# A change to a kernel

A Trainium2 kernel in raw Bass. Each change is traced through the code before it is run; then its result is given, and at the end why.

## The inputs

From the reference program:

~~~python
kernel_name = 'mk_adj_resnorm_d2_adj_r2_c49436'
_drawn_inputs = setup_inputs
def setup_inputs(seed: int=0):
    np.random.seed(seed)
    _w = jnp.asarray
    def _rec_inputs():
        import jax
        import jax.numpy as jnp
        _gk = jax.random.key(seed)
        x = -0.0005207 + 1.001 * jax.random.normal(jax.random.fold_in(_gk, 1), (4096, 128), jnp.float32)
        _w = (1.0 + jnp.arange(4096, dtype=jnp.float32)) ** (-0.5)
        _w = _w / _w.mean()
        _pij = jnp.clip(0.000488281 * _w[:, None] * _w[None, :], 0.0, 1.0)
        _a = jax.random.uniform(jax.random.fold_in(_gk, 2), (4096, 4096)) < _pij
        adj = _a.astype(jnp.int32)
        return (x, adj)
    x, adj = _rec_inputs()
    def _L0_gnn_setup():
        import jax, jax.numpy as jnp
        import numpy as np
        THETA = 0.5
        ALPHA = 0.2
        NEG_INF = -9000000000000000.0
        key = jax.random.key(seed)
        k1, k2, k3, k4, k5 = jax.random.split(key, 5)
        N, F_IN, F_OUT = (4096, 128, 128)
        h = jax.random.normal(k1, (N, F_IN), dtype=jnp.float32)
        adj = jax.random.randint(k2, (N, N), 0, 2, dtype=jnp.int32)
        cv_values = jax.random.uniform(k3, (N,), dtype=jnp.float32)
        g = 1.414
        bw = g * np.sqrt(6.0 / (F_IN + F_OUT))
        W = jax.random.uniform(k4, (F_IN, F_OUT), dtype=jnp.float32, minval=-bw, maxval=bw)
        ba = g * np.sqrt(6.0 / (2 * F_OUT + 1))
        a = jax.random.uniform(k5, (2 * F_OUT, 1), dtype=jnp.float32, minval=-ba, maxval=ba)
        return {'h': h, 'adj': adj, 'cv_values': cv_values, 'W': W, 'a': a}
    _L0_gnn_all = _L0_gnn_setup()
    _L0_gnn_in = {k: v for k, v in _L0_gnn_all.items() if k in ('cv_values', 'W', 'a')}
    del _L0_gnn_all
    def _L1_gnn_setup():
        import jax, jax.numpy as jnp
        import numpy as np
        N, D, H = (4096, 128, 128)
        KEEP_RATIO = 0.5
        TEMP = 1.0
        COS_EPS = 0.0001
        NEG = -9000000000000000.0
        def _cos_normalize(x):
            n = jnp.linalg.norm(x, axis=-1, keepdims=True)
            return x / jnp.maximum(n, COS_EPS)
        key = jax.random.key(seed)
        k1, k2, k3, k4 = jax.random.split(key, 4)
        features = jax.random.normal(k1, (N, D), dtype=jnp.float32)
        adj = jax.random.randint(k2, (N, N), 0, 2, dtype=jnp.int32)
        Wq = jax.random.normal(k3, (H, D), dtype=jnp.float32) * 0.001
        Wk = jax.random.normal(k4, (H, D), dtype=jnp.float32) * 0.001
        return {'features': features, 'adj': adj, 'Wq': Wq, 'Wk': Wk}
    _L1_gnn_all = _L1_gnn_setup()
    _L1_gnn_in = {k: v for k, v in _L1_gnn_all.items() if k in ('Wq', 'Wk')}
    del _L1_gnn_all
    return {'x': x, 'adj': adj, 'L0_gnn_cv_values': _L0_gnn_in['cv_values'], 'L0_gnn_W': _L0_gnn_in['W'], 'L0_gnn_a': _L0_gnn_in['a'], 'L1_gnn_Wq': _L1_gnn_in['Wq'], 'L1_gnn_Wk': _L1_gnn_in['Wk']}
def setup_inputs(seed=0):
    import zlib
    import numpy as np
    out = dict(_drawn_inputs(seed))
    spreads = {}
    factors = {}
    for name, (base, spread) in spreads.items():
        noise = np.random.default_rng([zlib.crc32(name.encode()), seed]).standard_normal(out[name].shape)
        drawn = base * np.exp(spread * noise) if base else spread * noise
        out[name] = jnp.asarray(drawn.astype(out[name].dtype))
    for name, factor in factors.items():
        out[name] = (out[name] * factor).astype(out[name].dtype)
    return out
~~~

## The kernel

This version passes the check below. Parts that the changes do not touch are left out, as marked.

~~~python
import concourse.bass as bass
from concourse import mybir
from contextlib import ExitStack
P = 128
ROWS = 512
SUBS = ROWS // P
CHUNK = 1024
THETA = 0.5
ALPHA = 0.2
NEG_INF = -9e15
EPS = 1e-5
COS_EPS = 1e-4
KEEP = 0.5
SPREAD = 60.0
ONE8 = 56
QK_SCALE = 16.0
# ... lines 17 to 19 left out
RSQRT_BITS = float(0x5F3759DF)
# ... lines 21 to 23 left out
        self.engine, self.sem, self.per, self.n, self.base = engine, sem, per, 0, 0
    def begin(self, turn):
        self.base, self.n = turn * self.per, 0
    def step(self, ins):
        ins.then_inc(self.sem, 1)
        self.n += 1
        assert self.n <= self.per
    def wait(self):
        self.engine.wait_ge(self.sem, self.base + self.n)
    def link(self, ins):
        self.step(ins)
        self.wait()
    def end(self):
        assert self.n == self.per, self.n
def build(nc, x, adj, cv, W, a, Wq, Wk, out, spread=SPREAD):
    fp32, fp16, i32, u8, f8 = (mybir.dt.float32, mybir.dt.float16, mybir.dt.int32, mybir.dt.uint8,
                               mybir.dt.float8e4)
    ALU = mybir.AluOpType
    ACT = mybir.ActivationFunctionType
    AX = mybir.AxisListType.X
    N = x.shape[0]
    NT = N // P
    NB = N // ROWS
    QC = N // CHUNK
    UN = NT // 2
    UC = CHUNK // (2 * P)
    assert QC % 2 == 0 and NB % 2 == 0
    F1_DONE = NT // 4 + NT // 2 + 5
# ... lines 52 to 58 stand in the diff
            return ctx.enter_context(nc.sbuf_tensor(name, shape, dt))
        def pb(name, shape, dt):
            return ctx.enter_context(nc.psum_tensor(name, shape, dt))
        def sem(name):
            return ctx.enter_context(nc.semaphore(name))
        XN = sb("x_rows", [P, NT, P], fp32)
        WH = sb("wh", [P, NT, P + 2], fp32)
# ... lines 66 to 74 stand in the diff
        H = sb("h", [P, SUBS, P], fp32)
        MN = sb("h_neg", [P, SUBS, P], fp32)
# ... lines 77 to 80 left out
        SQ = sb("squares", [P, 2 * SUBS, P], fp32)
        DG = sb("diagonals", [P, 2 * SUBS, P], fp32)
        NR = sb("norms", [P, 3, 2 * SUBS], fp32)
        ident = sb("ident", [P, P], fp32)
        neg16 = sb("neg16", [P, P], fp16)
# ... lines 86 to 92 left out
        BD = sb("col_factors", [P, 3, NT], fp32)
# ... lines 94 to 100 left out
        SC = sb("exp_scales", [P, 4], fp32)
        FLAG = sb("flag", [P, 1], i32)
        PB = sb("p_shift", [P, 1], fp32)
        S4 = sb("small", [P, 4, SUBS], fp32)
        MV = sb("mean_var", [P, 3, SUBS], fp32)
        BS = sb("bn", [P, SUBS, 6], fp32)
        RS = sb("rstd", [P, 3, SUBS], fp32)
        XT = QK[:, 0:2, :].bitcast(fp32).rearrange("p a b -> p (a b)")
        T = pb("t_banks", [P, 2, 2, ROWS], fp32)
        X = pb("x_banks", [P, 4, ROWS], fp32)
        R = WORK[:, 0:2, :]
        WM = WORK[:, 2:6, :]
        def tiles(ap):
            return ap.rearrange("p (c f) -> p c f", f=P)
# ... lines 115 to 124 stand in the diff
                self.os_ready = sem(f"os_ready{tag}")
                self.h_psum = sem(f"h_psum{tag}")
                self.h_split = sem(f"h_split{tag}")
                self.ex_ready = sem(f"ex_ready{tag}")
                self.x1_ready = sem(f"x1_ready{tag}")
                self.x1t_psum = sem(f"x1t_psum{tag}")
                self.x1t_ready = sem(f"x1t_ready{tag}")
                self.qk_psum = sem(f"qk_psum{tag}")
                self.sq_ready = sem(f"sq_ready{tag}")
                self.diag_ready = sem(f"diag_ready{tag}")
                self.qkt_psum = sem(f"qkt_psum{tag}")
                self.qk_done = sem(f"qk_done{tag}")
# ... lines 137 to 142 stand in the diff
        def fin_act_x1t(act, f, e):
            act.wait_ge(f.x1t_psum, e + 1)
            nc.scalar.copy(X1T[:, :], E0).then_inc(f.x1t_ready, 1)
        def fin_act_squares(act, f, e):
            act.wait_ge(f.qk_psum, e + 1)
            rows = X[:, 1:3, :].rearrange("p a n -> p (a n)")
            nc.scalar.copy(QKR[:, :, :].rearrange("p c f -> p (c f)"), rows)
            nc.scalar.activation(SQ[:, :, :].rearrange("p c f -> p (c f)"), rows, ACT.Square).then_inc(f.sq_ready, 1)
        def fin_pe_x1t(pe, f, e):
            pe.wait_ge(f.x1_ready, e + 1)
            for c in range(SUBS):
                last = nc.tensor.transpose(E0[:, c * P:(c + 1) * P], Y[:, c, :], ident[:, :])
            last.then_inc(f.x1t_psum, 1)
        def fin_pe_qk(pe, f, e):
            pe.wait_ge(f.x1t_ready, e + 1)
            for c in range(SUBS):
                last = nc.tensor.matmul(X[:, 1 + c // 2, c % 2 * 2 * P:(c % 2 + 1) * 2 * P],
                                        X1T[:, c * P:(c + 1) * P], WT[:, 1:3, :].rearrange("p k n -> p (k n)"),
                                        start=True, stop=True)
            last.then_inc(f.qk_psum, 1)
        def fin_pe_qkt(pe, f, e):
            pe.wait_ge(f.diag_ready, e + 1)
            for c in range(SUBS):
                for w in range(2):
                    last = nc.tensor.matmul(X[:, 1 + w, c * P:(c + 1) * P], QKR[:, 2 * c + w, :], DG[:, 2 * c + w, :],
                                            start=True, stop=True)
            last.then_inc(f.qkt_psum, 1)
        def fin_dve_x1(dve, f, e, ch):
            ch.begin(e)
            dve.wait_ge(f.ex_ready, e + 1)
# ... lines 173 to 222 stand in the diff
            last.then_inc(f.diag_ready, 1)
        def fin_dve_split(dve, f, e, ch):
# ... lines 225 to 231 stand in the diff
        h_chain = sem("h_chain")
        with nc.Block() as block:
            @block.sync
            def _(sp):
                sp.dma_start(XN[:, :, :], x.rearrange("(t p) f -> p t f", p=P)).then_inc(x_in, 16)
                sp.dma_start(WX[:, 0:P], W).then_inc(w_in, 16)
                sp.dma_start(WL[:, 0, :], Wq).then_inc(w_in, 16)
                sp.dma_start(WL[:, 1, :], Wk).then_inc(w_in, 16)
                with nc.allow_non_contiguous_dma(reason="two short vectors, once"):
                    sp.dma_start(A2[:, :], a.rearrange("(k p) o -> p (k o)", p=P)).then_inc(a_in, 16)
                    sp.dma_start(G[:, 0, :], cv.rearrange("(t p) -> p t", p=P)).then_inc(cv_in, 16)
                def load(b, q):
                    src = adj[bass.ds(b * ROWS, ROWS), q * CHUNK:(q + 1) * CHUNK]
                    sp.dma_start(STAGE[:, q % 2, :].rearrange("p (c j) -> p c j", j=CHUNK),
                                 src.rearrange("(c p) j -> p c j", p=P)).then_inc(adj_in[q % 2], 16)
                def chunks(b, first):
                    for q in range(QC):
                        if not (first and q < 2):
                            sp.wait_ge(t_ready, (b * QC + q - 1) * UC)
                        load(b, q)
# ... lines 252 to 287 left out
            def _(act):
                for k in range(NT // 4):
                    act.wait_ge(pe_setup, 1 + k)
                    nc.scalar.copy(XT[:, k * ROWS:(k + 1) * ROWS], T[:, k // 2 % 2, k % 2, :]).then_inc(act_setup, 1)
                act.wait_ge(dve_setup, 5 + NT // 2)
                nc.scalar.activation(BD[:, 0, :], WH[:, :, P + 1], ACT.Exp, bias=SH[:, 0:1],
                                     scale=SC[:, 0:1]).then_inc(act_setup, 1)
                nc.scalar.activation(BD[:, 2, :], WH[:, :, P + 1], ACT.Exp, bias=SH[:, 1:2],
                                     scale=SC[:, 1:2]).then_inc(act_setup, 1)
                nc.scalar.activation(G[:, 1, :], G[:, 0, :], ACT.Exp, scale=SC[:, 3:4]).then_inc(act_setup, 1)
                for k in range(NB):
                    act.wait_ge(pe_setup, F1_DONE + 1 + k)
                    nc.scalar.activation(RB[:, k * ROWS:(k + 1) * ROWS], T[:, k // 2 % 2, k % 2, :], ACT.Exp,
# ... lines 301 to 360 stand in the diff
                def link(ins):
                    own[0] += 1
                    ins.then_inc(dve_chain, 1)
                    dve.wait_ge(dve_chain, own[0])
# ... lines 365 to 369 left out
                nc.vector.tensor_scalar(WA1[:, :], ones[:, :], WX[:, P:P + 1], None, ALU.mult).then_inc(dve_setup, 1)
# ... lines 371 to 397 left out
                nc.vector.tensor_scalar(SH[:, 0:2], SC[:, 0:2], SG[:, 1:2], -1.0, ALU.mult, ALU.mult)
                nc.vector.tensor_tensor(SH[:, 2:3], SC[:, 2:3], SG[:, 1:2], ALU.mult).then_inc(dve_setup, 1)
                dve.wait_ge(pe_setup, F1_DONE)
                link(nc.vector.tensor_reduce(MWH[:, :], X[:, 2, :].rearrange("p (t f) -> p f t", f=P), AX, ALU.add))
# ... lines 402 to 408 stand in the diff
                    if not (first and u < 4):
                        dve.wait_ge(pv_done, g - 3)
# ... lines 411 to 420 stand in the diff
                def head(e):
                    hc.begin(e)
# ... lines 423 to 463 stand in the diff
                pe.wait_ge(consts, 2)
                for k in range(NT // 4):
# ... lines 466 to 502 left out
                def transposes(b, u, first):
                    g = b * UN + u
                    q = u // UC
# ... lines 506 to 512 stand in the diff
                            last = nc.tensor.transpose(T[:, u % 2, h, c * P:(c + 1) * P],
                                                       STAGE[:, q % 2, j0:j0 + P].bitcast(fp32), ident[:, :])
                    last.then_inc(t_ready, 1)
                def sums(b, u, first):
                    if u == 0 and not first:
                        pe.wait_ge(fin.os_ready, b)
                    pe.wait_ge(w_ready, b * UN + u + 1)
                    for h in range(2):
                        jt = 2 * u + h
# ... lines 522 to 524 left out
                def head(e):
                    pe.wait_ge(fin.os_ready, e + 1)
# ... lines 527 to 529 left out
                    for c in range(SUBS):
# ... lines 531 to 559 stand in the diff
        f2_diag, f2_psum, f2_copied = sem("f2_diag"), sem("f2_psum"), sem("f2_copied")
        att_ready, p_ready, pt_psum, pt_copied = sem("att_ready"), sem("p_ready"), sem("pt_psum"), sem("pt_copied")
        hp_psum, hp_read = sem("hp_psum"), sem("hp_read")
        wide_chain, tile_chain = sem("wide_chain"), sem("tile_chain")
# ... lines 564 to 567 left out
        with nc.Block() as block:
            @block.sync
            def _(sp):
                wide = sp.value_load(FLAG[0:1, 0:1], min_val=0, max_val=1)
                with sp.If(wide > 0):
                    with sp.Fori(0, NB) as e:
                        for c in range(SUBS):
                            sp.wait_ge(rows_free, e * SUBS + c + 1)
                            sp.dma_start(AR, adj[bass.ds(e * ROWS + c * P, P), :]).then_inc(rows_in, 16)
# ... lines 577 to 595 left out
            def _(dve):
# ... lines 597 to 600 left out
                with dve.If(wide > 0):
# ... lines 602 to 609 left out
                    with dve.Fori(0, NB) as e:
# ... lines 611 to 633 left out
                        nc.vector.tensor_scalar(MN[:, :, :].rearrange("p c f -> p (c f)"),
# ... lines 635 to 643 stand in the diff
                with pool.If(wide > 0):
                    with pool.Fori(0, NB) as e:
                        pool.dma_start(XN[:, bass.ds(e * SUBS, SUBS), :],
                                       x[bass.ds(e * ROWS, ROWS), :].rearrange("(c p) f -> p c f", p=P))\
                            .then_inc(wide_in, 16)
                        pool.wait_ge(wide_in, 16 * (e + 1))
            @block.tensor
            def _(pe):
                wide = pe.value_load(FLAG[0:1, 0:1], min_val=0, max_val=1)
                with pe.If(wide > 0):
# ... lines 654 to 659 left out
                    with pe.Fori(0, NB) as e:
                        for c in range(SUBS):
# ... lines 662 to 672 left out
                            for j in range(NT):
                                last = nc.tensor.matmul(X[:, 3, 0:P], PT[:, j * P:(j + 1) * P], WH[:, j, 0:P],
                                                        start=(j == 0), stop=(j == NT - 1))
                            last.then_inc(hp_psum, 1)
# ... lines 677 to 711 stand in the diff
                    g = b * UN + u
                    act.wait_ge(s_ready, g + 1)
                    if not (first and u < 2):
                        act.wait_ge(split_done, g - 1)
                    nc.scalar.activation(P32[:, u % 2, :], T[:, u % 2, :, :].rearrange("p h i -> p (h i)"), ACT.Exp,
                                         scale=1.0 / (QK_SCALE * QK_SCALE), bias=PB[:, 0:1]).then_inc(exp_done, 1)
                def copy_out(e, k):
                    act.wait_ge(pv2_done, (e + 1) * UN)
                    nc.scalar.copy(OS[:, :], X[:, k, :]).then_inc(os2_ready, 1)
                def pair(bb, first):
                    for k in range(2):
# ... lines 723 to 729 stand in the diff
                    pair(bb, False)
                copy_out(NB - 1, 1)
# ... lines 732 to 790 stand in the diff
                    for h in range(2):
                        jt = 2 * u + h
                        s = T[:, u % 2, h, :]
                        qhi, qlo = QK[:, 0, jt * P:(jt + 1) * P], QK[:, 1, jt * P:(jt + 1) * P]
# ... lines 795 to 801 stand in the diff
                        pe.wait_ge(os2_ready, b - 1)
                    pe.wait_ge(split_done, b * UN + u + 1)
                    for h in range(2):
                        jt = 2 * u + h
# ... lines 806 to 811 left out
                def head(e):
                    pe.wait_ge(os2_ready, e + 1)
                    for c in range(SUBS):
                        last = nc.tensor.transpose(E0[:, c * P:(c + 1) * P], OS[:, c * P:(c + 1) * P], ident[:, :])
                    last.then_inc(prop_psum, 1)
                def pair(bb, first):
                    for k in range(2):
                        b = 2 * bb + k
                        for u in range(UN):
                            scores(b, u, k, first and k == 0)
                            if u > 0:
# ... lines 823 to 829 stand in the diff
                    pair(bb, False)
                sums(NB - 1, UN - 1, 1, False)
                head(NB - 1)
# ... lines 833 to 848 left out
~~~

## The check

Each version is built for the chip and then run in the instruction-level simulator with its race detector on. The run must end, and the outputs must be finite and agree with the reference within bounds. A version can fail by a data race, a semaphore race, a deadlock, NaN or inf, wrong values, a read of memory that it has not written, or a refusal by the build. The simulator fills memory that was never written with NaN and refuses most reads of bytes that still belong to an earlier tile. The race detector takes semaphore waits and drains, with what follows from them, as order. Queue order serves between TensorE's matmuls and transposes, except in the row-tile case below; on another engine it does not order a compute instruction's write after an earlier compute instruction's read, whatever the distance. It also counts as data races, when nothing orders them, two engines on one PSUM bank and 32-partition quadrant, reads included; two matmuls from different row tiles of one tiling mode into one bank and quadrant; and two Pool instructions in which different Q7 cores both read or both write the same 16 partitions, the cores being counted from each operand's start partition. A wait on an engine's compute instruction covers its earlier compute instructions. Most reads of SBUF or PSUM bytes last written under another tensor's name are refused, padding included.

## Change 1, to the kernel above

~~~diff
--- before.py
+++ after.py
@@ -52,7 +52,6 @@
     DVE_SETUP = NT // 2 + 6
     def at(u):
         return u * UN // 16
-    mask_dram = nc.dram_tensor("mask_t", (NB, P, NT * ROWS), u8).ap()
     ctx = ExitStack()
     with ctx:
         def sb(name, shape, dt):
@@ -66,9 +65,9 @@
         QK = sb("qk_t", [P, 4, N], fp16)
         VV = sb("v_parts", [P, 2, NT, P], fp16)
         RB = sb("r_rows", [P, N], fp32)
-        STAGE = sb("stage", [P, 2, 4 * CHUNK], i32)
+        STAGE = sb("stage", [P, 2, SUBS * CHUNK], i32)
         WORK = sb("work", [P, 6, 2 * ROWS], fp32)
-        MB = sb("mask_bytes", [P, 2, UC, 2 * ROWS], u8)
+        NE8 = sb("no_edge", [P, 2, SUBS * CHUNK], u8)
         DEN = sb("den", [P, 2, ROWS], fp32)
         DENF = sb("den_folded", [P, ROWS], fp32)
         OS = sb("out_t", [P, ROWS], fp32)
@@ -115,10 +114,10 @@
         E0, DENP = X[:, 3, :], X[:, 1, 0:SUBS]
         x_in, w_in, a_in, cv_in = sem("x_in"), sem("w_in"), sem("a_in"), sem("cv_in")
         adj_in = [sem("adj_in0"), sem("adj_in1")]
-        mask_out = [sem("mask_out0"), sem("mask_out1")]
         consts, id0 = sem("consts"), sem("id0")
         pe_setup, dve_setup, act_setup = sem("pe_setup"), sem("dve_setup"), sem("act_setup")
-        t_ready, mask_ready, relu_ready = sem("t_ready"), sem("mask_ready"), sem("relu_ready")
+        t_ready, relu_ready = sem("t_ready"), sem("relu_ready")
+        w_half = sem("w_half")
         w_ready, pv_done, den_added, den_folded = sem("w_ready"), sem("pv_done"), sem("den_added"), sem("den_folded")
         class Finish:
             def __init__(self, tag):
@@ -137,6 +136,12 @@
                 self.chain = sem(f"finish_chain{tag}")
                 self.qk_chain = sem(f"qk_chain{tag}")
         fin, gen = Finish(""), Finish("_wide")
+        def steps(part, n):
+            for _ in range(n):
+                next(part, None)
+        def whole(part):
+            for _ in part:
+                pass
         def fin_act_exp(act, f, e):
             act.wait_ge(f.h_split, e + 1)
             nc.scalar.activation(EX[:, :, :], MN[:, :, :], ACT.Exp).then_inc(f.ex_ready, 1)
@@ -173,50 +178,82 @@
             hf, yf = H[:, :, :].rearrange("p c f -> p (c f)"), Y[:, :, :].rearrange("p c f -> p (c f)")
             exf = EX[:, :, :].rearrange("p c f -> p (c f)")
             xb = XN[:, bass.ds(e * SUBS, SUBS), :].rearrange("p c f -> p (c f)")
-            ch.link(nc.vector.scalar_tensor_tensor(out=hf, in0=hf, scalar=0.0, in1=xb, op0=ALU.max, op1=ALU.add))
-            ch.link(nc.vector.scalar_tensor_tensor(out=yf, in0=exf, scalar=-1.0, in1=hf, op0=ALU.add, op1=ALU.add))
-            norm(dve, ch)
+            ch.step(nc.vector.scalar_tensor_tensor(out=hf, in0=hf, scalar=0.0, in1=xb, op0=ALU.max, op1=ALU.add))
+            yield
+            ch.wait()
+            ch.step(nc.vector.scalar_tensor_tensor(out=yf, in0=exf, scalar=-1.0, in1=hf, op0=ALU.add, op1=ALU.add))
+            yield
+            ch.wait()
+            yield from norm(dve, ch)
             vh = VV[:, 0, bass.ds(e * SUBS, SUBS), 0:P - 1]
             vl = VV[:, 1, bass.ds(e * SUBS, SUBS), 0:P - 1]
             ch.step(nc.vector.tensor_scalar(vh, Y[:, :, 0:P - 1], V_SCALE, None, ALU.mult))
-            ch.link(nc.vector.tensor_copy(xb, yf))
+            ch.step(nc.vector.tensor_copy(xb, yf))
+            yield
+            ch.wait()
             nc.vector.scalar_tensor_tensor(out=vl, in0=Y[:, :, 0:P - 1], scalar=V_SCALE, in1=vh,
                                            op0=ALU.mult, op1=ALU.subtract).then_inc(f.x1_ready, 1)
             ch.end()
         RSQRT_STEPS = 2 + 3 * NEWTON
         def rsqrt(ch, v, y, t):
-            ch.link(nc.vector.tensor_scalar(t.bitcast(i32), v.bitcast(i32), 1, None, ALU.logical_shift_right))
-            ch.link(nc.vector.tensor_scalar(y.bitcast(i32), t.bitcast(i32), -1.0, RSQRT_BITS, ALU.mult, ALU.add))
+            ch.step(nc.vector.tensor_scalar(t.bitcast(i32), v.bitcast(i32), 1, None, ALU.logical_shift_right))
+            yield
+            ch.wait()
+            ch.step(nc.vector.tensor_scalar(y.bitcast(i32), t.bitcast(i32), -1.0, RSQRT_BITS, ALU.mult, ALU.add))
             for _ in range(NEWTON):
-                ch.link(nc.vector.tensor_tensor(t, y, y, ALU.mult))
-                ch.link(nc.vector.scalar_tensor_tensor(out=t, in0=t, scalar=-0.5, in1=v, op0=ALU.mult, op1=ALU.mult))
-                ch.link(nc.vector.scalar_tensor_tensor(out=y, in0=t, scalar=1.5, in1=y, op0=ALU.add, op1=ALU.mult))
+                yield
+                ch.wait()
+                ch.step(nc.vector.tensor_tensor(t, y, y, ALU.mult))
+                yield
+                ch.wait()
+                ch.step(nc.vector.scalar_tensor_tensor(out=t, in0=t, scalar=-0.5, in1=v, op0=ALU.mult, op1=ALU.mult))
+                yield
+                ch.wait()
+                ch.step(nc.vector.scalar_tensor_tensor(out=y, in0=t, scalar=1.5, in1=y, op0=ALU.add, op1=ALU.mult))
+            yield
+            ch.wait()
         NORM_STEPS = 6 + RSQRT_STEPS
         X1_STEPS = NORM_STEPS + 4
         def norm(dve, ch):
             for c in range(SUBS):
                 last = nc.vector.bn_stats(BS[:, c, :], Y[:, c, :])
-            ch.link(last)
+            ch.step(last)
+            yield
+            ch.wait()
             nc.vector.tensor_tensor(MV[:, 0, :], BS[:, :, 1], BS[:, :, 4], ALU.add)
             nc.vector.tensor_tensor(MV[:, 1, :], BS[:, :, 1], BS[:, :, 4], ALU.subtract)
-            ch.link(nc.vector.tensor_tensor(MV[:, 2, :], BS[:, :, 2], BS[:, :, 5], ALU.add))
+            ch.step(nc.vector.tensor_tensor(MV[:, 2, :], BS[:, :, 2], BS[:, :, 5], ALU.add))
+            yield
+            ch.wait()
             nc.vector.tensor_scalar(MV[:, 0, :], MV[:, 0, :], 0.5, None, ALU.mult)
-            ch.link(nc.vector.scalar_tensor_tensor(out=MV[:, 1, :], in0=MV[:, 1, :], scalar=P / 4, in1=MV[:, 1, :],
+            ch.step(nc.vector.scalar_tensor_tensor(out=MV[:, 1, :], in0=MV[:, 1, :], scalar=P / 4, in1=MV[:, 1, :],
                                                    op0=ALU.mult, op1=ALU.mult))
-            ch.link(nc.vector.tensor_tensor(MV[:, 1, :], MV[:, 1, :], MV[:, 2, :], ALU.add))
-            ch.link(nc.vector.tensor_scalar(RS[:, 0, :], MV[:, 1, :], 1.0 / P, EPS, ALU.mult, ALU.add))
-            rsqrt(ch, RS[:, 0, :], RS[:, 1, :], RS[:, 2, :])
+            yield
+            ch.wait()
+            ch.step(nc.vector.tensor_tensor(MV[:, 1, :], MV[:, 1, :], MV[:, 2, :], ALU.add))
+            yield
+            ch.wait()
+            ch.step(nc.vector.tensor_scalar(RS[:, 0, :], MV[:, 1, :], 1.0 / P, EPS, ALU.mult, ALU.add))
+            yield
+            ch.wait()
+            yield from rsqrt(ch, RS[:, 0, :], RS[:, 1, :], RS[:, 2, :])
             for c in range(SUBS):
                 last = nc.vector.tensor_scalar(Y[:, c, :], Y[:, c, :], MV[:, 0, c:c + 1], RS[:, 1, c:c + 1],
                                                ALU.subtract, ALU.mult)
-            ch.link(last)
+            ch.step(last)
+            yield
+            ch.wait()
         QK_STEPS = 3 + RSQRT_STEPS
         def fin_dve_diagonals(dve, f, e, ch):
             ch.begin(e)
             dve.wait_ge(f.sq_ready, e + 1)
-            ch.link(nc.vector.tensor_reduce(NR[:, 0, :], SQ[:, :, :], AX, ALU.add))
-            ch.link(nc.vector.tensor_scalar(NR[:, 0, :], NR[:, 0, :], COS_EPS * COS_EPS, None, ALU.max))
-            rsqrt(ch, NR[:, 0, :], NR[:, 1, :], NR[:, 2, :])
+            ch.step(nc.vector.tensor_reduce(NR[:, 0, :], SQ[:, :, :], AX, ALU.add))
+            yield
+            ch.wait()
+            ch.step(nc.vector.tensor_scalar(NR[:, 0, :], NR[:, 0, :], COS_EPS * COS_EPS, None, ALU.max))
+            yield
+            ch.wait()
+            yield from rsqrt(ch, NR[:, 0, :], NR[:, 1, :], NR[:, 2, :])
             for k in range(2 * SUBS):
                 last = nc.vector.tensor_scalar(DG[:, k, :], ident[:, :], NR[:, 1, k:k + 1], QK_SCALE,
                                                ALU.mult, ALU.mult)
@@ -225,7 +262,9 @@
             dve.wait_ge(f.qkt_psum, e + 1)
             parts = QK[:, :, bass.ds(e * ROWS, ROWS)].rearrange("p (w s) n -> p w s n", s=2)
             hi, lo = parts[:, :, 0, :], parts[:, :, 1, :]
-            ch.link(nc.vector.tensor_copy(hi, X[:, 1:3, :]))
+            ch.step(nc.vector.tensor_copy(hi, X[:, 1:3, :]))
+            yield
+            ch.wait()
             nc.vector.tensor_tensor(lo, X[:, 1:3, :], hi, ALU.subtract).then_inc(f.qk_done, 1)
             ch.end()
         dve_chain = sem("dve_chain")
@@ -301,60 +340,41 @@
                                          bias=SH[:, 2:3], scale=SC[:, 2:3]).then_inc(act_setup, 1)
                 act.wait_ge(dve_setup, DVE_SETUP)
                 act.wait_ge(act_setup, NT // 4 + 3 + NB)
-                def relu(b, u):
+                def relu(b, u, first):
+                    if not (first and u < 2):
+                        act.wait_ge(w_ready, b * UN + u - 1)
+                        act.reg_mov(spare, 0)
                     for h in range(2):
                         jt = 2 * u + h
                         last = nc.scalar.activation(R[:, u % 2, h * ROWS:(h + 1) * ROWS],
                                                     RB[:, bass.ds(b * ROWS, ROWS)], ACT.Relu,
                                                     bias=BD[:, 1, jt:jt + 1], scale=BD[:, 2, jt:jt + 1])
                     last.then_inc(relu_ready, 1)
-                def bytes_out(b, u, first):
-                    act.wait_ge(w_ready, b * UN + u + 1)
-                    q = u // UC
-                    if u % UC == 0 and not (first and q < 2):
-                        act.wait_ge(mask_out[q % 2], 16 * (b * (QC // 2) + q // 2))
-                    nc.scalar.activation(MB[:, q % 2, u % UC, :], T[:, u % 2, :, :].bitcast(i32)
-                                         .rearrange("p h i -> p (h i)"), ACT.Copy,
-                                         bias=float(ONE8), scale=-float(ONE8)).then_inc(mask_ready, 1)
-                def store(b, q):
-                    act.wait_ge(mask_ready, (b * QC + q + 1) * UC)
-                    act.dma_start(mask_dram[bass.ds(b, 1), :, q * CHUNK * SUBS:(q + 1) * CHUNK * SUBS]
-                                  .rearrange("b p n -> p (b n)"),
-                                  MB[:, q % 2, :, :].rearrange("p u n -> p (u n)")).then_inc(mask_out[q % 2], 16)
                 def copy_out(e):
                     act.wait_ge(pv_done, (e + 1) * UN)
                     nc.scalar.copy(OS[:, :], X[:, 0, :]).then_inc(fin.os_ready, 1)
-                def run_block(b, first):
+                def run_block(b, behind):
                     for u in range(UN):
-                        relu(b, u)
-                        if u > 0:
-                            bytes_out(b, u - 1, first)
-                        elif not first:
-                            bytes_out(b - 1, UN - 1, False)
-                        if u % UC == 1 and u > UC:
-                            store(b, u // UC - 1)
-                        elif u == 1 and not first:
-                            store(b - 1, QC - 1)
-                        if not first:
-                            if u == at(1):
-                                copy_out(b - 1)
-                            if u == at(5):
-                                fin_act_exp(act, fin, b - 1)
-                            if u == at(10):
-                                fin_act_x1t(act, fin, b - 1)
-                            if u == at(11):
-                                fin_act_squares(act, fin, b - 1)
-                run_block(0, True)
-                with act.Fori(1, NB) as b:
-                    run_block(b, False)
-                bytes_out(NB - 1, UN - 1, False)
+                        relu(b, u, behind == 0)
+                        if u == at(0) and behind > 1:
+                            fin_act_x1t(act, fin, b - 2)
+                        if u == at(1) and behind > 0:
+                            copy_out(b - 1)
+                        if u == at(2) and behind > 1:
+                            fin_act_squares(act, fin, b - 2)
+                        if u == at(8) and behind > 0:
+                            fin_act_exp(act, fin, b - 1)
+                spare = act.alloc_register("spare")
+                run_block(0, 0)
+                run_block(1, 1)
+                with act.Fori(2, NB) as b:
+                    run_block(b, 2)
+                fin_act_x1t(act, fin, NB - 2)
                 copy_out(NB - 1)
-                store(NB - 1, QC - 1)
+                fin_act_squares(act, fin, NB - 2)
                 fin_act_exp(act, fin, NB - 1)
                 fin_act_x1t(act, fin, NB - 1)
                 fin_act_squares(act, fin, NB - 1)
-                for k in range(2):
-                    act.wait_ge(mask_out[k], 16 * NB * QC // 2)
             @block.vector
             def _(dve):
                 own = [0]
@@ -402,7 +422,7 @@
                 link(nc.vector.tensor_scalar(MWH[:, :], MWH[:, :], 1.0 / N, None, ALU.mult))
                 dve.wait_ge(act_setup, NT // 4 + 1)
                 nc.vector.tensor_scalar(BD[:, 1, :], BD[:, 0, :], -1.0, None, ALU.mult).then_inc(dve_setup, 1)
-                def unit(b, u, first):
+                def unit(b, u, first, finish, n):
                     g = b * UN + u
                     dve.wait_ge(relu_ready, g + 1)
                     dve.wait_ge(t_ready, g + 1)
@@ -411,10 +431,11 @@
                         dve.wait_ge(den_added, b * (UN - 1) + (max(u - 4, 1) if u >= 4 else u - 3))
                     for h in range(2):
                         jt = 2 * u + h
-                        last = nc.vector.scalar_tensor_tensor(
+                        nc.vector.scalar_tensor_tensor(
                             out=WM[:, u % 4, h * ROWS:(h + 1) * ROWS], in0=R[:, u % 2, h * ROWS:(h + 1) * ROWS],
-                            scalar=BD[:, 0, jt:jt + 1], in1=T[:, u % 2, h, :].bitcast(i32), op0=ALU.add, op1=ALU.mult)
-                    last.then_inc(w_ready, 1)
+                            scalar=BD[:, 0, jt:jt + 1], in1=T[:, u % 2, h, :].bitcast(i32), op0=ALU.add, op1=ALU.mult)\
+                            .then_inc(w_half if h == 0 else w_ready, 1)
+                        steps(finish, n)
                 hc = Chain(dve, h_chain, 7)
                 xc = Chain(dve, fin.chain, X1_STEPS)
                 qc = Chain(dve, fin.qk_chain, QK_STEPS)
@@ -423,41 +444,55 @@
                     dve.wait_ge(fin.h_psum, e + 1)
                     den, gb = DENP, G[:, 1, bass.ds(e * SUBS, SUBS)]
                     hc.step(nc.vector.tensor_scalar(S4[:, 0, :], den, 0.0, None, ALU.is_equal))
-                    hc.link(nc.vector.tensor_tensor(S4[:, 1, :], den, gb, ALU.mult))
-                    hc.link(nc.vector.tensor_tensor(S4[:, 1, :], S4[:, 1, :], S4[:, 0, :], ALU.add))
-                    hc.link(nc.vector.reciprocal(S4[:, 2, :], S4[:, 1, :]))
-                    hc.link(nc.vector.tensor_tensor(S4[:, 2, :], S4[:, 2, :], gb, ALU.mult))
+                    hc.step(nc.vector.tensor_tensor(S4[:, 1, :], den, gb, ALU.mult))
+                    yield
+                    hc.wait()
+                    hc.step(nc.vector.tensor_tensor(S4[:, 1, :], S4[:, 1, :], S4[:, 0, :], ALU.add))
+                    yield
+                    hc.wait()
+                    hc.step(nc.vector.reciprocal(S4[:, 2, :], S4[:, 1, :]))
+                    yield
+                    hc.wait()
+                    hc.step(nc.vector.tensor_tensor(S4[:, 2, :], S4[:, 2, :], gb, ALU.mult))
+                    yield
+                    hc.wait()
                     for c in range(SUBS):
                         last = nc.vector.tensor_scalar(H[:, c, :], E0[:, c * P:(c + 1) * P], S4[:, 2, c:c + 1], None,
                                                        ALU.mult)
-                    hc.link(last)
+                    hc.step(last)
+                    yield
+                    hc.wait()
                     for c in range(SUBS):
                         last = nc.vector.scalar_tensor_tensor(out=H[:, c, :], in0=MWH[:, :], scalar=S4[:, 0, c:c + 1],
                                                               in1=H[:, c, :], op0=ALU.mult, op1=ALU.add)
-                    hc.link(last)
+                    hc.step(last)
+                    yield
+                    hc.wait()
                     nc.vector.tensor_scalar(MN[:, :, :].rearrange("p c f -> p (c f)"),
                                             H[:, :, :].rearrange("p c f -> p (c f)"), 0.0, None, ALU.min)\
                         .then_inc(fin.h_split, 1)
                     hc.end()
-                def run_block(b, first):
+                def finishes(b, behind):
+                    if behind > 0:
+                        yield from head(b - 1)
+                    if behind > 1:
+                        yield from fin_dve_diagonals(dve, fin, b - 2, qc)
+                    if behind > 0:
+                        yield from fin_dve_x1(dve, fin, b - 1, xc)
+                    if behind > 1:
+                        yield from fin_dve_split(dve, fin, b - 2, qc)
+                def run_block(b, behind):
+                    part = finishes(b, behind)
                     for u in range(UN):
-                        unit(b, u, first)
-                        if not first:
-                            if u == at(4):
-                                head(b - 1)
-                            if u == at(6):
-                                fin_dve_x1(dve, fin, b - 1, xc)
-                            if u == at(12):
-                                fin_dve_diagonals(dve, fin, b - 1, qc)
-                            if u == at(15):
-                                fin_dve_split(dve, fin, b - 1, qc)
-                run_block(0, True)
-                with dve.Fori(1, NB) as b:
-                    run_block(b, False)
-                head(NB - 1)
-                fin_dve_x1(dve, fin, NB - 1, xc)
-                fin_dve_diagonals(dve, fin, NB - 1, qc)
-                fin_dve_split(dve, fin, NB - 1, qc)
+                        unit(b, u, behind == 0, part, 2 * 16 // UN if u >= at(4) else 0)
+                    whole(part)
+                run_block(0, 0)
+                run_block(1, 1)
+                with dve.Fori(2, NB) as b:
+                    run_block(b, 2)
+                whole(finishes(NB, 2))
+                whole(fin_dve_diagonals(dve, fin, NB - 1, qc))
+                whole(fin_dve_split(dve, fin, NB - 1, qc))
             @block.tensor
             def _(pe):
                 pe.wait_ge(x_in, 16)
@@ -506,7 +541,7 @@
                     if u % UC == 0:
                         pe.wait_ge(adj_in[q % 2], 16 * (b * (QC // 2) + q // 2 + 1))
                     if not (first and u < 2):
-                        pe.wait_ge(mask_ready, g - 1)
+                        pe.wait_ge(w_ready, g - 1)
                     for h in range(2):
                         for c in range(SUBS):
                             j0 = c * CHUNK + (2 * (u % UC) + h) * P
@@ -531,29 +566,33 @@
                         last = nc.tensor.matmul(DENP[:, c:c + 1], DENF[:, c * P:(c + 1) * P], ones[:, 0:1],
                                                 start=True, stop=True)
                     last.then_inc(fin.h_psum, 1)
-                def run_block(b, first):
+                def run_block(b, behind):
                     for u in range(UN):
-                        transposes(b, u, first)
+                        transposes(b, u, behind == 0)
                         if u > 0:
-                            sums(b, u - 1, first)
-                        elif not first:
+                            sums(b, u - 1, behind == 0)
+                        elif behind > 0:
                             sums(b - 1, UN - 1, False)
-                        if not first:
-                            if u == at(3):
-                                head(b - 1)
-                            if u == at(9):
-                                fin_pe_x1t(pe, fin, b - 1)
-                            if u == at(10):
-                                fin_pe_qk(pe, fin, b - 1)
-                            if u == at(14):
-                                fin_pe_qkt(pe, fin, b - 1)
-                run_block(0, True)
-                with pe.Fori(1, NB) as b:
-                    run_block(b, False)
+                        if u == at(0) and behind > 1:
+                            fin_pe_x1t(pe, fin, b - 2)
+                        if u == at(1) and behind > 1:
+                            fin_pe_qk(pe, fin, b - 2)
+                        if u == at(3) and behind > 0:
+                            head(b - 1)
+                        if u == at(12) and behind > 1:
+                            fin_pe_qkt(pe, fin, b - 2)
+                run_block(0, 0)
+                run_block(1, 1)
+                with pe.Fori(2, NB) as b:
+                    run_block(b, 2)
                 sums(NB - 1, UN - 1, False)
+                fin_pe_x1t(pe, fin, NB - 2)
+                fin_pe_qk(pe, fin, NB - 2)
+                pe.wait_ge(fin.sq_ready, NB - 1)
+                head(NB - 1)
+                fin_pe_qkt(pe, fin, NB - 2)
+                fin_pe_x1t(pe, fin, NB - 1)
                 pe.wait_ge(fin.qk_done, NB - 1)
-                head(NB - 1)
-                fin_pe_x1t(pe, fin, NB - 1)
                 fin_pe_qk(pe, fin, NB - 1)
                 fin_pe_qkt(pe, fin, NB - 1)
         wide_in, rows_in, rows_free = sem("wide_in"), sem("rows_in"), sem("rows_free")
@@ -635,9 +674,9 @@
                                                 H[:, :, :].rearrange("p c f -> p (c f)"), 0.0, None, ALU.min)\
                             .then_inc(gen.h_split, 1)
                         dve.wait_ge(wide_in, 16 * (e + 1))
-                        fin_dve_x1(dve, gen, e, xc)
-                        fin_dve_diagonals(dve, gen, e, qc)
-                        fin_dve_split(dve, gen, e, qc)
+                        whole(fin_dve_x1(dve, gen, e, xc))
+                        whole(fin_dve_diagonals(dve, gen, e, qc))
+                        whole(fin_dve_split(dve, gen, e, qc))
             @block.gpsimd
             def _(pool):
                 wide = pool.value_load(FLAG[0:1, 0:1], min_val=0, max_val=1)
@@ -677,35 +716,49 @@
                         fin_pe_x1t(pe, gen, e)
                         fin_pe_qk(pe, gen, e)
                         fin_pe_qkt(pe, gen, e)
-        mask_in = [sem("mask_in0"), sem("mask_in1")]
+        adj2_in = [sem("adj2_in0"), sem("adj2_in1")]
+        ne_ready = sem("ne_ready")
         s_ready, exp_done, hi_done, split_done = sem("s_ready"), sem("exp_done"), sem("hi_done"), sem("split_done")
         pv2_done, os2_ready, prop_psum, y_ready = sem("pv2_done"), sem("os2_ready"), sem("prop_psum"), sem("y_ready")
         out_done, out_chain = sem("out_done"), sem("out_chain")
         P32 = WORK[:, 0:2, :]
         PH = WORK[:, 2:4, :].bitcast(fp16).rearrange("p a (s n) -> p (a s) n", s=2)
         PL = WORK[:, 4:6, :].bitcast(fp16).rearrange("p a (s n) -> p (a s) n", s=2)
-        M8 = STAGE[:, :, :].bitcast(f8)
-        MU = STAGE[:, :, :].bitcast(u8)
+        N8 = NE8[:, :, :].bitcast(f8)
         with nc.Block() as block:
             @block.sync
             def _(sp):
-                def load(b, k):
-                    sp.dma_start(MU[:, k, 0:NT * ROWS], mask_dram[bass.ds(b, 1), :, :].rearrange("b p n -> p (b n)"))\
-                        .then_inc(mask_in[k], 16)
+                def load(b, q):
+                    src = adj[bass.ds(b * ROWS, ROWS), q * CHUNK:(q + 1) * CHUNK]
+                    sp.dma_start(STAGE[:, q % 2, :].rearrange("p (c j) -> p c j", j=CHUNK),
+                                 src.rearrange("(c p) j -> p c j", p=P)).then_inc(adj2_in[q % 2], 16)
                 def store(e):
                     sp.wait_ge(y_ready, e + 1)
                     sp.dma_start(out[bass.ds(e * ROWS, ROWS), :].rearrange("(c p) f -> p c f", p=P),
                                  Y[:, :, :]).then_inc(out_done, 16)
-                load(0, 0)
-                load(1, 1)
-                with sp.Fori(0, NB // 2 - 1) as bb:
-                    for k in range(2):
-                        sp.wait_ge(s_ready, (2 * bb + k + 1) * UN)
-                        load(2 * bb + k + 2, k)
-                        store(2 * bb + k)
-                store(NB - 2)
+                def chunks(b, first):
+                    for q in range(QC):
+                        if not (first and q < 2):
+                            sp.wait_ge(ne_ready, b * QC + q - 1)
+                        load(b, q)
+                chunks(0, True)
+                with sp.Fori(1, NB) as b:
+                    chunks(b, False)
+                    store(b - 1)
                 store(NB - 1)
                 sp.wait_ge(out_done, 16 * NB)
+            @block.gpsimd
+            def _(pool):
+                def chunks(b, first):
+                    for q in range(QC):
+                        pool.wait_ge(adj2_in[q % 2], 16 * (b * (QC // 2) + q // 2 + 1))
+                        if not (first and q < 2):
+                            pool.wait_ge(s_ready, (b * QC + q - 1) * UC)
+                        pool.tensor_scalar(NE8[:, q % 2, :], STAGE[:, q % 2, :], -float(ONE8), float(ONE8),
+                                           ALU.mult, ALU.add).then_inc(ne_ready, 1)
+                chunks(0, True)
+                with pool.Fori(1, NB) as b:
+                    chunks(b, False)
             @block.scalar
             def _(act):
                 def unit(b, u, first):
@@ -723,7 +776,7 @@
                         b = 2 * bb + k
                         for u in range(UN):
                             unit(b, u, first and k == 0)
-                            if u == at(2) and not (first and k == 0):
+                            if u == at(1) and not (first and k == 0):
                                 copy_out(b - 1, 1 - k)
                 pair(0, True)
                 with act.Fori(1, NB // 2) as bb:
@@ -732,59 +785,79 @@
             @block.vector
             def _(dve):
                 oc = Chain(dve, out_chain, 9 + NORM_STEPS)
-                def unit(b, u, first):
+                def unit(b, u, first, part, n):
                     g = b * UN + u
                     dve.wait_ge(exp_done, g + 1)
                     if not (first and u < 4):
                         dve.wait_ge(pv2_done, g - 3)
                     nc.vector.tensor_copy(PH[:, u % 4, :], P32[:, u % 2, :]).then_inc(hi_done, 1)
+                    steps(part, n)
                     dve.wait_ge(hi_done, g + 1)
                     nc.vector.tensor_tensor(PL[:, u % 4, :], P32[:, u % 2, :], PH[:, u % 4, :], ALU.subtract)\
                         .then_inc(split_done, 1)
+                    steps(part, n)
                 def finish(e):
                     oc.begin(e)
                     dve.wait_ge(prop_psum, e + 1)
                     x1 = XN[:, bass.ds(e * SUBS, SUBS), :]
                     den = E0.rearrange("p (c f) -> p c f", f=P)[:, :, P - 1]
-                    oc.link(nc.vector.tensor_scalar(S4[:, 0, :], den, 0.0, None, ALU.is_equal))
-                    oc.link(nc.vector.tensor_tensor(S4[:, 1, :], den, S4[:, 0, :], ALU.add))
-                    oc.link(nc.vector.reciprocal(S4[:, 2, :], S4[:, 1, :]))
+                    oc.step(nc.vector.tensor_scalar(S4[:, 0, :], den, 0.0, None, ALU.is_equal))
+                    yield
+                    oc.wait()
+                    oc.step(nc.vector.tensor_tensor(S4[:, 1, :], den, S4[:, 0, :], ALU.add))
+                    yield
+                    oc.wait()
+                    oc.step(nc.vector.reciprocal(S4[:, 2, :], S4[:, 1, :]))
+                    yield
+                    oc.wait()
                     for c in range(SUBS):
                         last = nc.vector.tensor_scalar(H[:, c, :], E0[:, c * P:(c + 1) * P], S4[:, 2, c:c + 1], None,
                                                        ALU.mult)
-                    oc.link(last)
-                    oc.link(nc.vector.tensor_reduce(S4[:, 3, :], H[:, :, 0:P - 1], AX, ALU.add))
+                    oc.step(last)
+                    yield
+                    oc.wait()
+                    oc.step(nc.vector.tensor_reduce(S4[:, 3, :], H[:, :, 0:P - 1], AX, ALU.add))
+                    yield
+                    oc.wait()
                     oc.step(nc.vector.tensor_scalar(H[:, :, P - 1], S4[:, 3, :], -1.0, None, ALU.mult))
-                    oc.link(nc.vector.tensor_scalar(S4[:, 1, :], S4[:, 0, :], 1.0 - KEEP, 1.0 + KEEP, ALU.mult, ALU.add))
+                    oc.step(nc.vector.tensor_scalar(S4[:, 1, :], S4[:, 0, :], 1.0 - KEEP, 1.0 + KEEP, ALU.mult, ALU.add))
+                    yield
+                    oc.wait()
                     if not (isinstance(e, int) and e == 0):
                         dve.wait_ge(out_done, 16 * e)
                     for c in range(SUBS):
                         last = nc.vector.tensor_scalar(Y[:, c, :], XN[:, bass.ds(e * SUBS + c, 1), :]
                                                        .rearrange("p a f -> p (a f)"), S4[:, 1, c:c + 1], None, ALU.mult)
-                    oc.link(last)
+                    oc.step(last)
+                    yield
+                    oc.wait()
                     yf = Y[:, :, :].rearrange("p c f -> p (c f)")
-                    oc.link(nc.vector.scalar_tensor_tensor(out=yf, in0=H[:, :, :].rearrange("p c f -> p (c f)"),
+                    oc.step(nc.vector.scalar_tensor_tensor(out=yf, in0=H[:, :, :].rearrange("p c f -> p (c f)"),
                                                            scalar=1.0 - KEEP, in1=yf, op0=ALU.mult, op1=ALU.add))
-                    norm(dve, oc)
+                    yield
+                    oc.wait()
+                    yield from norm(dve, oc)
                     nc.vector.nop().then_inc(y_ready, 1)
                     oc.end()
                 def pair(bb, first):
                     for k in range(2):
                         b = 2 * bb + k
+                        young = first and k == 0
+                        part = iter(()) if young else finish(b - 1)
                         for u in range(UN):
-                            unit(b, u, first and k == 0)
-                            if u == at(4) and not (first and k == 0):
-                                finish(b - 1)
+                            unit(b, u, young, part, 2 * 16 // UN if u >= at(4) else 0)
+                        whole(part)
                 pair(0, True)
                 with dve.Fori(1, NB // 2) as bb:
                     pair(bb, False)
-                finish(NB - 1)
+                whole(finish(NB - 1))
             @block.tensor
             def _(pe):
                 def scores(b, u, k, first):
                     g = b * UN + u
-                    if u == 0:
-                        pe.wait_ge(mask_in[k], 16 * (b // 2 + 1) if isinstance(b, int) else 8 * (b - k) + 16)
+                    q = u // UC
+                    if u % UC == 0:
+                        pe.wait_ge(ne_ready, b * QC + q + 1)
                     if not (first and u < 2):
                         pe.wait_ge(exp_done, g - 1)
                     khi, klo = QK[:, 2, bass.ds(b * ROWS, ROWS)], QK[:, 3, bass.ds(b * ROWS, ROWS)]
@@ -795,7 +868,10 @@
                         nc.tensor.matmul(s, qhi, khi, start=True, stop=False)
                         nc.tensor.matmul(s, qhi, klo, start=False, stop=False)
                         nc.tensor.matmul(s, qlo, khi, start=False, stop=False)
-                        last = nc.tensor.matmul(s, neg16[:, :], M8[:, k, jt * ROWS:(jt + 1) * ROWS], start=False, stop=True)
+                        for c in range(SUBS):
+                            j0 = c * CHUNK + (2 * (u % UC) + h) * P
+                            last = nc.tensor.matmul(s[:, c * P:(c + 1) * P], N8[:, q % 2, j0:j0 + P], neg16[:, :],
+                                                    start=False, stop=(c == SUBS - 1))
                     last.then_inc(s_ready, 1)
                 def sums(b, u, k, first):
                     if u == 0 and not first:
@@ -823,7 +899,7 @@
                                 sums(b, u - 1, k, first)
                             elif not (first and k == 0):
                                 sums(b - 1, UN - 1, 1 - k, first)
-                            if u == at(4) and not (first and k == 0):
+                            if u == at(3) and not (first and k == 0):
                                 head(b - 1)
                 pair(0, True)
                 with pe.Fori(1, NB // 2) as bb:
~~~

### Trace

1. The diff in order, using N=4096, NT=32, NB=8, UN=16, QC=4, UC=4, at(u)=u.
 - Allocations: `mask_dram` and `MB` go; `NE8` (u8, 2 x 4096 bytes) comes.
 - Semaphores: `mask_*` go; `w_half`, `adj2_in`, `ne_ready` come.
 - The finish helpers (`fin_dve_x1`, `rsqrt`, `norm`, `fin_dve_diagonals`, `fin_dve_split`, `head`, `finish`) become generators that yield before each chain wait; `steps` and `whole` drive them.
 - ACT: `relu` waits on `w_ready`; `bytes_out` and `store` go. x1t and squares are now two blocks behind; `copy_out` and exp are one behind.
 - DVE: each half of a unit advances `finishes` by two.
 - PE: `transposes` wait on `w_ready`; x1t at 0, qk at 1, `head` at 3, qkt at 12; the tail is reordered.
 - Second pass: SP reloads `adj`, Pool makes `NE8`, PE multiplies `N8` by `neg16`, and the DVE finish is spread out.

2. Slots of R and T. `relu(b,u)` waits for `w_ready >= g-1`, where g=16b+u. That is unit g-2 finished, the last reader of R slot u%2. `transposes` wait for the same count, which covers the DVE read of T slot u%2; ACT no longer reads T here. `w_ready` is raised only by half 1, and the wait covers half 0, which is earlier on DVE. Nothing printed waits on `w_half`. This closes.

3. Chains. Does a yield between `step` and `wait` break a count? `wait` uses `base + n`, and only the owner of a chain changes its n. `qc` begins in diagonals and ends in split, with `xc` used between them. QK steps are reduce, max, rsqrt and the hi copy, which is 3+RSQRT_STEPS. X1 steps are 2+NORM+2. Both equal the constants. `whole(part)` empties the generator inside each loop body, so no step escapes its `Fori`. Closed.

4. Deadlock in the spread finish. DVE first meets `h_psum >= b` after half 0 of unit 4. PE `head(b-1)` at u=3 needs `sums(b,2)`, hence DVE unit 2, and `os_ready >= b` from ACT at u=1. Both come earlier, so there is no cycle.
 - The number of yields depends on NEWTON, whose line is left out. Split starts at call 22+6*NEWTON, counted from u=4 with four calls per unit. NEWTON=2 gives call 34, in unit 12; 3 gives call 40, in unit 13.
 - PE qkt at u=12 needs only `w_ready` of unit 11, so those values do not stall. A value of 1 would put the split in unit 10 and stall. That line is unseen, so nothing rests on it.
 - x1 starts in unit 8 for 2 or 3. ACT exp at u=8 needs `relu(8)`, hence unit 6 only. No cycle.

5. Banks of X. Bank 0 holds the sums, banks 1 and 2 hold qk and qkt, bank 3 is E0, and `DENP = X[:, 1, 0:SUBS]` lies in bank 1. Order in PE block b (b>=2): u=0 `fin_pe_x1t(b-2)` writes E0; u=1 `fin_pe_qk(b-2)` writes banks 1 and 2; u=3 `head(b-1)` writes E0 and DENP; u=12 qkt writes banks 1 and 2.
 - Can qk(b-2) overwrite what split(b-3) still reads? Split is the last part of DVE block b-1, after `x1_ready`, so `x1_ready` does not cover it. But `sums(b,0)`, issued just before qk, waits for `w_ready >= 16b+1`, raised by DVE after `whole(part)`. That covers split. Closed.
 - Can head's E0 transposes meet the ACT copy of E0? qk waited for `x1t_ready >= b-1` earlier on PE. Closed.

6. Can head's DENP write meet the ACT reads of banks 1 and 2? `fin_act_squares(act, fin, b-2)` reads `X[:, 1:3, :]` twice, on all 128 partitions, and ends with `sq_ready`. It is issued at ACT u=2, after `relu(b,2)`. PE `head(b-1)` writes `DENP[:, c:c+1]`, in bank 1 on the same partitions, at u=3. What PE waits for by then, taking b=2, beside `x1_ready >= 1`, which DVE raises in block 1:
 - `transposes(2,3)`: `w_ready >= 34`, which is unit (2,1).
 - `sums(2,2)`: `w_ready >= 35`, which is unit (2,2). That unit waited for `relu_ready >= 35`, raised by `relu(2,2)`. In ACT order that is immediately before squares, so squares is not covered.
 - `os_ready >= 2`: raised by `copy_out(1)` at ACT u=1, also before squares.
 - `x1t_ready >= 1`: from ACT u=0.
 - Adjacency loads: paced by `t_ready`, which PE raises itself.
 The first ACT increment after squares is `relu(2,3)`. Only unit (2,3) consumes it, and PE first waits for that unit in `sums(2,3)` at u=4. DVE's own wait on `sq_ready` sits in diagonals, after `head`'s generator part, so it follows PE's head.

7. Could the lines left out of PE `head` supply the order? Three lines stand between `os_ready` and the DENP loop. The diff leaves them alone, and in the old version they served a schedule whose qk(b-1) came after head(b-1). The denominator that head uses belongs to block b-1, so a wait on it would concern earlier work than squares(b-2) in block b. The tail has an explicit `pe.wait_ge(fin.sq_ready, NB - 1)` before `head(NB - 1)`; no such printed wait stands in `run_block`.

8. Does timing hide it? After `w_ready` reaches 16b+1, ACT runs `relu(b,2)` and then two passes over 1024 columns. By the Trainium skill's ScalarE page, at 0.833 ns per element, each pass takes about 1 µs. DVE meanwhile needs two units of two 512-element instructions before PE may reach head. The two spans are comparable, and no semaphore decides between them. The Trainium skill's PSUM page says that a TensorE write and a ScalarE read of one bank and quadrant collide, disjoint columns included. Here the bytes also overlap: columns 0 to 3 of bank 1 are q values that squares copies into QKR.

9. The other buffers of the first pass. SQ, QKR and DG are rewritten only behind `qk_psum` or `sq_ready`, which follow the older qkt and diagonals. Y is written by x1(b-1) after `h_psum`, which follows x1t(b-2) on PE. DVE's read of DENP comes in unit 4, after `relu_ready >= 16b+5`, so it does follow squares. Only the PE side is open.

10. Second pass. A load of chunk g (g=4b+q) waits for `ne_ready >= g-1`: chunk g-2 has been read. Pool's write of `NE8` waits for `s_ready >= 4(g-1)`: the units of chunk g-2 are done. PE waits for `ne_ready >= g+1`. NE8 is 56 where there is no edge and 0 otherwise. `N8` is a view of the same tensor, written before it is read. Operands `[128,128]` on both sides give a `[j, i]` output per 128 columns, adding onto written bits. `store(b-1)` after the loads of block b makes no cycle: DVE's `out_done` wait concerns store(b-2). NE8 replaces MB byte for byte.

11. Weighing: the riskiest access is PE's DENP write at u=3 against ACT's squares at u=2, and no printed line closes it from b=2 on. It is unordered on every schedule. Wrong values would be only a consequence, and the NEWTON stall is conditional on an unseen value. The forecast is a data race on PSUM bank 1, with an unseen wait in `head` as the remaining chance of a pass.

Verdict before the run: it fails with a data race (chance of passing: 12 in 100).

### Result

The version deadlocked.

~~~text
DeadlockException: Deadlock detected!
simulate(): machine quiescent with 27 timeline(s) still parked — deadlock:
  core 0 I-1911: parked on SemWait { wait: SyncWait { sync_type: semaphore, id: 114, ant_name: Some("w_ready"), wait_mode: sem_ge_imm, wait_value: Some(23), wait_reg: None }, receive_overhead_ns: 29 }
  core 0 I-220: parked on SemWait { wait: SyncWait { sync_type: semaphore, id: 114, ant_name: Some("w_ready"), wait_mode: sem_ge_reg, wait_value: None, wait_reg: Some("Pool_tmp_216") }, receive_overhead_ns: 8 }
  core 0 I-431: parked on SemWait { wait: SyncWait { sync_type: semaphore, id: 114, ant_name: Some("w_ready"), wait_mode: sem_ge_imm, wait_value: Some(23), wait_reg: None }, receive_overhead_ns: 8 }
[cut]
~~~

## Trying a fix

The message, cut, parks I-1911 and I-431 on `w_ready` at 23; I-220's value is in a Pool register. In block 1 `relu(1,8)` and `transposes(1,8)` want 23, which is unit (1,6). Step 4 overlooked that with `behind` 1 `finishes` skips the diagonals. `head` yields six times, so call 7, after half 1 of unit 5, posts `h_split` and waits for `ex_ready` at 1. The added `u == at(8)` puts that exp behind `relu(1,8)`: a cycle. The exp must come behind a relu that needs unit 5 at most; u=7 wants 22, already posted. Moving the ACT line leaves DVE's spread intact. Step 6's open order, hidden here, is closed too: PE waits for `sq_ready` at `b - 1` before `head(b - 1)`.

~~~diff
--- before.py
+++ after.py
@@ -363,5 +363,5 @@
                         if u == at(2) and behind > 1:
                             fin_act_squares(act, fin, b - 2)
-                        if u == at(8) and behind > 0:
+                        if u == at(7) and behind > 0:
                             fin_act_exp(act, fin, b - 1)
                 spare = act.alloc_register("spare")
@@ -578,4 +578,6 @@
                         if u == at(1) and behind > 1:
                             fin_pe_qk(pe, fin, b - 2)
+                        if u == at(3) and behind > 1:
+                            pe.wait_ge(fin.sq_ready, b - 1)
                         if u == at(3) and behind > 0:
                             head(b - 1)
~~~

`relu(1,7)` needs unit 5, whose `w_ready` precedes the DVE wait, and `h_split` is posted just before that wait, so the exp can run. The added PE wait needs only squares at ACT u=2, fed by qk at PE u=1, so it makes no cycle and orders the DENP write after the reads of bank 1. What remains is the left-out NEWTON, where 1 would stall the split, and the second pass, which has not run yet. Chance of passing: 84 in 100.

The patched version passed the check.

The run confirms that both passes end without the stall; it was not made on a chip. The patch cures: the exp now stands on ACT before `relu(1,8)`, the first ACT wait in block 1 that needs unit (1,6). More exactly, `transposes(1,8)` does want 23, but PE stops earlier, at u=7, in `sums(1, 6)`, which also waits for 23. The `sq_ready` wait holds back `head`'s E0 transposes as well as DENP; no run tested that hunk alone.

## Why change 1 failed

The rule comes from the code: a wait must not precede, on its engine, the increment its setter needs. The old order kept it: exp stood at ACT u=5, before `relu(b, 6)`, and x1 on DVE came after unit 6. A chip would hang as well, since the Trainium skill gives ScalarE and VectorE strict FIFO queues and lists unsatisfiable waits as a cause of hangs.

The trace in hindsight. Step 4 went wrong. It closed with "x1 starts in unit 8 for 2 or 3" and "No cycle", having counted only `behind` = 2, where the diagonals separate `head` from x1. Running the same count for block 1, and comparing unit 5 with `if u == at(8) and behind > 0:`, would have shown the stall whatever NEWTON is.

The race of steps 6 and 11 follows from the printed lines, apart from whatever the lines left out of PE `head` might add. It could arise only from b=2, and the failing run stopped in block 1, so it was not reached. Step 11 called it unordered on every schedule but did not see that the deadlock is met first.

To carry over. When finishing work is spread over a loop by counted generator steps, count the steps separately for each prologue block that skips a part, and compare the unit where each cross-engine wait lands with the unit where the other engine, itself paced by this one, raises it.
